# A change to a kernel

A Trainium2 kernel in raw Bass. Each change is traced through the code before it is run; then its result is given, and at the end why.

## The inputs

From the reference program:

~~~python
kernel_name = 'mk_xattn_seq_d2_seqx_r4_15ef7e'
~~~

The reference program's inputs, by name, type and shape:

~~~text
x: float32 [2, 512, 512]
ctx_2048: float32 [2, 1024, 512]
mask_Bx1xSxS2_ff0: float32 [2, 1, 512, 1024]
L0_xattn_Wq: float32 [512, 512]
L0_xattn_bq: float32 [512]
L0_xattn_Wk: float32 [512, 128]
L0_xattn_bk: float32 [128]
L0_xattn_Wv: float32 [512, 128]
L0_xattn_bv: float32 [128]
L0_xattn_Wo: float32 [512, 512]
L0_xattn_bo: float32 [512]
L0_xattn_gamma: float32 [512]
L0_xattn_beta: float32 [512]
L1_xattn_ln1_scale: float32 [512]
L1_xattn_ln1_offset: float32 [512]
L1_xattn_wq1: float32 [512, 2048]
L1_xattn_bq1: float32 [2048]
L1_xattn_wk1: float32 [512, 2048]
L1_xattn_bk1: float32 [2048]
L1_xattn_wv1: float32 [512, 2048]
L1_xattn_bv1: float32 [2048]
L1_xattn_wo1: float32 [2048, 512]
L1_xattn_bo1: float32 [512]
L1_xattn_bias_k1: float32 [1, 1, 16, 128]
L1_xattn_bias_v1: float32 [1, 1, 16, 128]
L1_xattn_ln2_scale: float32 [512]
L1_xattn_ln2_offset: float32 [512]
L1_xattn_wq2: float32 [512, 2048]
L1_xattn_bq2: float32 [2048]
L1_xattn_wk2: float32 [512, 2048]
L1_xattn_bk2: float32 [2048]
L1_xattn_wv2: float32 [512, 2048]
L1_xattn_bv2: float32 [2048]
L1_xattn_wo2: float32 [2048, 512]
L1_xattn_bo2: float32 [512]
L1_xattn_bias_k2: float32 [1, 1, 16, 128]
L1_xattn_bias_v2: float32 [1, 1, 16, 128]
L1_xattn_ln_mlp_scale: float32 [512]
L1_xattn_ln_mlp_offset: float32 [512]
L1_xattn_w_fc1: float32 [512, 2048]
L1_xattn_b_fc1: float32 [2048]
L1_xattn_w_fc2: float32 [2048, 512]
L1_xattn_b_fc2: float32 [512]
~~~

## The kernel

This version passes the check below. Parts that the changes do not touch are left out, as marked.

~~~python
from contextlib import ExitStack
import numpy as np
import concourse.bass as bass
from concourse import mybir
F32 = mybir.dt.float32
F32R = mybir.dt.float32r
BF16 = mybir.dt.bfloat16
F16 = mybir.dt.float16
ALU = mybir.AluOpType
ACT = mybir.ActivationFunctionType
AX = mybir.AxisListType
P = 128
B, L, S, D = 2, 512, 1024, 512
CT, LT, ST = D // P, L // P, S // P
# ... lines 15 to 17 left out
PAIRS = HEADS // 2
F = 2048
FPAIRS = F // 256
SCALE0 = HD ** -0.5
SCALE1 = KD ** -0.5
assert HD == 16
EPS0, EPS1 = 1e-6, 1e-5
Q_ORDER = (0, 0, 1, 1, 0, 2)
K_ORDER = (0, 1, 0, 1, 2, 0)
STACK = HD * len(Q_ORDER)
KVP = KVH // 2
UNIT = 2 * GROUPS
UNITS0 = KVP * LT
STEPS0 = UNITS0 * UNIT
RING = 2 * GROUPS
STEPS = 2 * LT
P_Q = (2, 3, 4, 5)
ROWS_OF_UNIT = (0, 0, 0, 1, 1, 1, 2, 1, 1, 2, 1, 1, 2, 1, 1, 1)
assert sum(ROWS_OF_UNIT) == LAYERS * PAIRS and len(ROWS_OF_UNIT) == UNITS0
U_PROJ0, U_MLP = 6, 2 * FPAIRS
U_B = U_PROJ0 + LT + U_MLP
M_K0, M_K1, M_V, M_START0 = (0, 1), (2, 3), (4, 5), 6
S_Q0, S_Q1, S_V2, S_V3, S_T, M_START = 0, 1, 2, 7, (3, 5, 8, 10), 12
V2, V3, PV0, Q0, K0, OUT0 = 0, 1, 2, 3, (4, 5), (6, 7, 8, 9)
Q1, K1, PV1, OUT1, V, M_PAIR = 10, (11, 13), 12, (14, 15, 16, 17), (18, 19), 20
L_V2, L_V3, L_PV0, L_T0, L_T1, L_OUT0, L_T2, L_T3 = 0, 1, 2, 3, 5, (7, 8, 9, 10), 11, 13
L_K0, L_PV1, L_OUT1, L_K1, L_V, M_LAST = (15, 17), 16, (18, 19, 20, 21), (22, 23), (24, 25), 26
E_V2, E_V3, E_PV0, E_T0, E_T1, E_OUT0, E_T2, E_T3 = 0, 1, 2, 3, 5, (7, 8, 9, 14), 10, 12
E_PV1, E_OUT1, M_END = 15, (16, 17, 18, 19), 20
M_S = [M_START0, M_START0 + M_START - 2 + PAIRS * M_PAIR - M_PAIR + M_LAST]
M_LOOP = [m + M_START - 2 for m in M_S]
M_TAIL = [m + (PAIRS - 1) * M_PAIR for m in M_LOOP]
M_B = M_TAIL[-1] + M_END
RING1 = 4
F_Q0, F_K0, F_Q1, F_K1 = 0, (1, 2), 3, (4, 5)
FS_K0, FS_K1, FS_Q0, FS_Q1 = (0, 1), (2, 3), 4, 5
F_PAIR, V_PAIR = 6, 4
X_LAYER = HEADS - 2
QK_B = 1 + LAYERS * PAIRS + FPAIRS // 2
V_B = LAYERS * PAIRS
VO_B = 2 * LAYERS * PAIRS + FPAIRS
ROWS = 2 + LAYERS
TURNS = 1 + LAYERS
TURN_ORDER = (2, 3, 0, 1)
PASSES = ((0, 0), (0, 1), (1, 0))
def build(nc, d):
    with ExitStack() as ctx:
        sems = {}
# ... lines 66 to 72 stand in the diff
            made = []
            for i in range(n):
                made.append(nc.alloc_sbuf_tensor_at(name if n == 1 else f"{name}{i}", shape, dt, offset=at[0]))
                at[0] += (size + 31) // 32 * 32
            return made[0] if n == 1 else made
        ctxT = sb("ctxT", [P, CT, S], F32R, 2)
        hT = sb("hT", [P, CT, L], F32R, 2)
        aT0 = nc.alloc_sbuf_tensor_at("aT0", [P, KVP, L], F32, offset=at[0] - 2 * CT * L * 4)
        w0o = nc.alloc_sbuf_tensor_at("w0o", [P, KVP, D], F32, offset=at[0] - CT * L * 4)
        bvr = nc.alloc_sbuf_tensor_at("bvr", [LAYERS * PAIRS, 2, 256], F32, offset=at[0])
        x_res = sb("x_res", [P, LT, D], F32)
        row = sb("row", [P, D], F32)
        stg_qk = sb("stg_qk", [P, 2, CT * 256], F32)
        tmp_lo = nc.alloc_sbuf_tensor_at("tmp_lo", [P, 512], F32, offset=at[0])
        stg_vo = sb("stg_vo", [P, 2, D], F32)
        bv_row = sb("bv_row", [P, 256], F32)
        ident = sb("ident", [P, P], F32)
        zero = sb("zero", [P, 1], F32)
        cols = sb("cols", [P, LAYERS * 4 * HEADS], F32)
        lnc = sb("lnc", [P, (LAYERS + 1) * 2 * CT], F32)
        cols0 = sb("cols0", [P, 5], F32)
        cols0q = sb("cols0q", [P, 4], F32)
        ones = sb("ones", [P, P], F32)
        colf = sb("colf", [P, F // P], F32)
        bv0 = sb("bv0", [P, P], F32)
# ... lines 98 to 103 stand in the diff
        v32 = sb("v32", [P, ST, KVH, 2 * HD], F32)
        mask = sb("mask", [P, LT, S], F32)
        loop0 = at[0]
        sm = sb("sm", [P, S], F32, 2)
        p0 = sb("p0", [P, S], F32, 2)
        pt0 = sb("pt0", [P, ST, P], F32, RING)
        small_at = at[0]
        nm0 = sb("nm0", [P, 2], F32)
        z0 = sb("z0", [P, 2, UNIT], F32)
        rz0 = sb("rz0", [P, 2, UNIT], F32)
        r0 = sb("r0", [P, UNIT, HD], F32, 2)
        rb0 = sb("rb0", [P, P], F32, 2)
        small_end = at[0]
        wob = sb("wob", [P, 2, D], F32, 2)
        acc = sb("acc", [P, LAYERS, D], F32)
        ends = [at[0]]
        at[0] = loop0
        w0q = sb("w0q", [P, CT, D], F32R, 2)
        w0kv = sb("w0kv", [P, CT, 256], F32R, 2)
        inputs_at = at[0] + 4096
        at[0] = inputs_at
        st_ctx = sb("st_ctx", [P, CT, S], F32)
        st_x = sb("st_x", [P, CT, L], F32)
        parts_at = at[0]
        st_kv = sb("st_kv", [P, CT, 256], F32)
        ends.append(at[0])
        at[0] = parts_at
        parts = sb("parts", [P, 3, 512], BF16, 3)
# ... lines 132 to 138 stand in the diff
        projected_at = at[0]
        kT = [sb(f"kT{h}_", [P, S], F32R, 2) for h in range(2)]
        qT = [sb(f"qT{h}_", [P, L], F32R, 2) for h in range(2)]
        v = sb("v", [P, ST, 256], F32R, 2)
        p = sb("p", [P, S], F32, 2)
        turned_at = at[0]
        pT = sb("pT", [P, 4, ST * P], F32R, 2)
        pb = sb("pb", [P, 4, ST * P], F32)
        gb = nc.alloc_sbuf_tensor_at("gb", [P, 2, D], F32, offset=at[0] - 4 * ST * P * 4)
        row1 = sb("row1", [P, D], F32)
        nmx = sb("nmx", [P, STEPS], F32)
        nm = sb("nm", [P, STEPS], F32)
        pext = sb("pext", [P, STEPS], F32)
        sums = sb("sums", [P, STEPS], F32)
        z = sb("z", [P, STEPS], F32)
        r = sb("r", [P, STEPS], F32)
        ends.append(at[0])
        at[0] = turned_at
        h_tok = sb("h_tok", [P, LT, D], F32)
        h_fea = sb("h_fea", [P, CT, L], F32)
        at[0] = projected_at
        g = sb("g", [P, L], F32, 2)
        gT = [[sb(f"gT{k}{i}_", [P, L], F32R, 2) for i in range(2)] for k in range(2)]
        at[0] = max(at[0], loop0)
        wo_even = sb("wo_even", [P, 2, D], F32R, 2)
        assert at[0] <= turned_at
        w2 = (wo_even, wo)
        assert max(ends) <= nc.sbuf_usable_end, (max(ends), nc.sbuf_usable_end)
        ps_s = [ctx.enter_context(nc.psum_tensor(f"ps_s{i}", [P, S], F32)) for i in range(2)]
        ps_t = [ctx.enter_context(nc.psum_tensor(f"ps_t{i}", [P, 512], F32)) for i in range(2)]
        ps_m = [ctx.enter_context(nc.psum_tensor(f"ps_m{i}", [P, 512], F32)) for i in range(2)]
        ring1 = [*ps_t, *ps_m]
        scr_k = nc.dram_tensor("scr_k", [2, P, 3, 512], BF16, kind="Internal").ap()
        scr_bv = nc.dram_tensor("scr_bv", [LAYERS * PAIRS, 256], F32, kind="Internal").ap()
        scr_q = nc.dram_tensor("scr_q", [4, P, 3, 512], BF16, kind="Internal").ap()
        const_in = sem("const_in")
        xres_in, kv_in, ctx_in, x_in = sem("xres_in"), sem("kv_in"), [sem(f"ctx_in{c}") for c in range(CT)], sem("x_in")
        mask_in, mask_rest, row_in, rows0_in = sem("mask_in"), sem("mask_rest"), sem("row_in"), sem("rows0_in")
        qk_in, vo_in, bv_in = sem("qk_in"), sem("vo_in"), sem("bv_in")
        scr_k_out, scr_q_out, stack_in, stack_rest = sem("scr_k_out"), sem("scr_q_out"), sem("stack_in"), sem("stack_rest")
        out_done = sem("out_done")
        const_made, zero_made = sem("const_made"), sem("zero_made")
        in_hi = sem("in_hi")
        kv_lo, ctx_lo, x_lo = sem("kv_lo"), sem("ctx_lo"), sem("x_lo")
        cols_scaled = sem("cols_scaled")
        wide_done = sem("wide_done")
        qk_hi, qk_lo, w0q_hi, w0q_lo = sem("qk_hi"), sem("qk_lo"), sem("w0q_hi"), sem("w0q_lo")
        vo_hi, vo_lo = sem("vo_hi"), sem("vo_lo")
# ... lines 187 to 193 left out
        rz0_done = sem("rz0_done")
        pv0_done, r0_done, rb0_filled, rb0_done = sem("pv0_done"), sem("r0_done"), sem("rb0_filled"), sem("rb0_done")
# ... lines 196 to 250 left out
        def _(sp):
# ... lines 252 to 264 left out
            def load_vo(use, src):
                sp.wait_ge(vo_lo, use + 1)
                sp.dma_start(stg_vo[:], src).then_inc(vo_in, 16)
# ... lines 268 to 281 left out
            def batch(b, last):
# ... lines 283 to 314 left out
                def load_wv(f):
                    load_vo(b * VO_B + 2 * f, d["wv"][f, :, :].rearrange("p (s n) -> p s n", s=2))
# ... lines 317 to 363 left out
                        sp.wait_ge(h_lo, CT * (b + 1) * TURNS)
                        load_kv(b + 1)
                    if fp == FPAIRS - 2 and not last:
                        load_ctx(b + 1, range(CT // 2, CT))
                        load_st_x(b + 1)
                if not last:
                    load_w0q(b + 1)
                for lt in range(LT):
                    sp.wait_ge(out_ready, b * LT + lt + 1)
                    sp.dma_start(d["out"][b, :, lt, :], x_res[:, lt, :]).then_inc(out_done, 16)
                sp.wait_ge(out_done, 16 * LT * (b + 1))
                apart()
            for j in range(4):
                sp.sem_inc(moved_in[j], 16)
            load_kv(0)
            load_ctx(0, range(CT // 2, CT))
            for dst, name in ((cols, "cols"), (cols0, "cols0"), (colf, "colf"), (lnc, "lnc"), (bv0, "bv0"),
                              (bvr, "bv")):
                src = d[name]
                sp.dma_start(dst[:], src.partition_broadcast(P) if name == "bv0" else src).then_inc(const_in, 16)
            load_st_x(0)
            load_w0q(0)
            sp.wait_ge(bv_made, 1)
            sp.dma_start(scr_bv, bvr[:, 0, :]).then_inc(bv_out, 16)
            sp.wait_ge(bv_out, 16)
            apart()
            with sp.Fori(0, B - 1) as b:
                batch(b, False)
            batch(B - 1, True)
        @block.gpsimd
        def _(pool):
            nc.gpsimd.memset(zero[:], 0.0).then_inc(zero_made, 1)
            pool.wait_ge(zero_made, 1)
            nc.gpsimd.memset(ones[:], 1.0)
            nc.gpsimd.memset(ident[:], 0.0).then_inc(const_made, 1)
            pool.wait_ge(const_made, 1)
            nc.gpsimd.affine_select(out=ident[:], in_=ident[:], compare_op=ALU.not_equal, fill=1.0, base=0,
                                    pattern=[[-1, P]], channel_multiplier=1).then_inc(const_made, 1)
            pool.sem_inc(proj_lo, 2)
            pool.sem_inc(qk_lo, 2)
            pool.sem_inc(vo_lo, 1)
            pool.sem_inc(moved_lo, 4)
            pool.sem_inc(row_added, 1)
            def lo(out, x, hi):
                return nc.gpsimd.tensor_tensor(out, x, f32(hi), ALU.subtract)
            def lo_qk(use, slot):
                pool.wait_ge(qk_hi, 2 * use + slot + 1)
                flat = [w[:, slot].rearrange("p c n -> p (c n)") for w in wa]
# ... lines 412 to 419 stand in the diff
            def lo_w0(b, use, w):
                staged = stg_qk[:].rearrange("p s (c n) -> p (s c) n", n=D)
                for i in range(CT):
                    if i == 0:
                        pool.wait_ge(w0q_hi, b + 1)
                    else:
                        pool.wait_ge(qk_hi, 2 * use + 2)
                    n = slice(i * P, (i + 1) * P)
                    lo(w[1][:, :, n], staged[:, :, n], w[0][:, :, n]).then_inc(w0q_lo, 1)
                pool.wait_ge(w0q_lo, CT * (b + 1))
                pool.sem_inc(qk_lo, 2)
            def add_row(of=row):
                nc.gpsimd.tensor_tensor(x_res[:], x_res[:], of[:].unsqueeze(1).to_broadcast([P, LT, D]),
                                        ALU.add).then_inc(row_added, 1)
            def lo_turn(k):
                for i in range(2):
                    pool.wait_ge(h_hi, CT * k + i + 1)
                    c = TURN_ORDER[i]
                    lo(hT[1][:, c, :], h_fea[:, c, :], hT[0][:, c, :]).then_inc(h_lo, 1)
                pool.wait_ge(h_lo, CT * (k + 1))
            def lo_kv(b):
                pool.wait_ge(in_hi, b * (CT + 2) + 1)
                lo(w0kv[1][:], st_kv[:], w0kv[0][:]).then_inc(kv_lo, 1)
            def lo_ctx(b, c):
                pool.wait_ge(in_hi, b * (CT + 2) + 1 + c + 1)
                lo(ctxT[1][:, c, :], st_ctx[:, c, :], ctxT[0][:, c, :]).then_inc(ctx_lo, 1)
            lo_w0(0, 0, w0q)
            def batch(b, last):
                def value_rows(f):
                    y, pr = divmod(f, PAIRS)
                    w, at_bias = wob[f % 2], (4 * y + 3) * HEADS + 2 * pr
                    pool.wait_ge(wob_in[f % 2], 16 * (b * PAIRS + f // 2 + 1))
                    nc.gpsimd.tensor_tensor(w[:], w[:], cols[:, at_bias:at_bias + 2].unsqueeze(2)
                                            .to_broadcast([P, 2, D]), ALU.mult).then_inc(wob_scaled, 1)
                    pool.wait_ge(wob_scaled, b * V_B + f + 1)
                    for s in range(2):
                        nc.gpsimd.tensor_tensor(acc[:, y, :], acc[:, y, :], w[:, s, :], ALU.add).then_inc(acc_done, 1)
                        pool.wait_ge(acc_done, (b * V_B + f) * 2 + s + 1)
                u0 = b * UNITS0
                for u in range(UNITS0):
                    if u == 2:
                        pool.wait_ge(xres_in, 16 * (b + 1))
                        pool.wait_ge(row_in, 16 * (2 * b + 1))
                        add_row()
                        pool.wait_ge(acc_in, 16 * (b + 1))
                        pool.wait_ge(const_in, 16 * 6)
                    for i in range(ROWS_OF_UNIT[u]):
                        value_rows(sum(ROWS_OF_UNIT[:u]) + i)
# ... lines 468 to 473 left out
                for y in range(LAYERS):
                    def lo_proj(k):
                        pool.wait_ge(proj_hi, V0 + k + 1)
                        dst = v_tiles(k)
                        lo(dst[1], proj[k % 2][:].rearrange("p (s n) -> p s n", s=2), dst[0]).then_inc(proj_lo, 1)
                    def lo_moved(x, js):
                        for j in js:
                            pool.wait_ge(moved_hi, 4 * x + j + 1)
                            lo(pT[1][:, j, :], f32(pT[1][:, j, :]), pT[0][:, j, :]).then_inc(moved_lo, 1)
# ... lines 483 to 501 left out
                    def pair(pr, first):
                        f = f0 + pr
                        x = x0 + 2 * pr
                        if not first:
# ... lines 506 to 508 left out
                    def body(pr, first):
                        nonlocal V0
                        f, x = pair(pr, first)
                        if not first:
# ... lines 513 to 528 left out
                        body(pr, False)
                    f, x = pair(PAIRS - 1, False)
                    V0 = (b * V_B + f) * V_PAIR
                    for i in range(2):
                        lo_proj(2 + i)
                    lo_o(b * VO_B + 2 * f + 1)
                    for i in range(2):
                        lo_qk(b * QK_B + 2 + f, i)
                    denominators(b * V_B + f, 1)
                    if y + 1 < LAYERS:
                        lo_v(b * VO_B + 2 * f + 2)
                lo_turn(b * TURNS + 2)
                lo_o(b * VO_B + 2 * V_B, w2[0])
                lo_o(b * VO_B + 2 * V_B + 1, w2[1])
                for fp in range(1, FPAIRS - 1):
                    if fp % 2 == 1:
                        lo_qk(b * QK_B + 2 + V_B + fp // 2, 0)
                    lo_o(b * VO_B + 2 * V_B + fp + 1, w2[(fp + 1) % 2])
                    if fp % 2 == 1:
                        lo_qk(b * QK_B + 2 + V_B + fp // 2, 1)
                    if fp == 2:
                        pool.wait_ge(ln_done, (b * 3 + 3) * LT)
                        pool.wait_ge(row_in, 16 * (2 * b + 2))
                    if 2 <= fp < 2 + LT:
                        lt = fp - 2
                        of_row = nc.gpsimd.tensor_tensor(x_res[:, lt, :], x_res[:, lt, :], row[:], ALU.add)
                    if fp == 1 + LT:
                        of_row.then_inc(row_added, 1)
                    if fp == 5 and not last:
                        lo_kv(b + 1)
                        lo_ctx(b + 1, 0)
                if not last:
                    lo_ctx(b + 1, 1)
                    lo_ctx(b + 1, 2)
                    lo_w0(b + 1, (b + 1) * QK_B, w0q)
            with pool.Fori(0, B - 1) as b:
                batch(b, False)
            batch(B - 1, True)
        @block.scalar
        def _(act):
            def copy(out, in_):
                return nc.scalar.activation(out, in_, ACT.Copy)
            def split_w0(use, w, n):
                act.wait_ge(qk_in, 16 * (use + 1))
                staged = stg_qk[:].rearrange("p s (c n) -> p (s c) n", n=D)
                return copy(w[0][:, :, n], staged[:, :, n])
            def split_qk(use, slot):
                act.wait_ge(qk_in, 16 * (use + 1))
# ... lines 577 to 583 stand in the diff
                copy(w[0][:], stg_vo[:]).then_inc(vo_hi, 1)
            def root(k):
                act.wait_ge(var_done, k + 1)
                nc.scalar.activation(lnv[:, 1, :], lnv[:, 0, :], ACT.Sqrt).then_inc(sqrt_done, 1)
            def turn_hi(k):
                for i, c in enumerate(TURN_ORDER):
                    act.wait_ge(h_done, CT * k + i + 1)
                    copy(hT[0][:, c, :], h_fea[:, c, :]).then_inc(h_hi, 1)
            def hi_kv(b):
                act.wait_ge(kv_in, 16 * (b + 1))
                copy(w0kv[0][:], st_kv[:]).then_inc(in_hi, 1)
            def hi_ctx(b, c):
                act.wait_ge(ctx_in[c], 16 * (b + 1))
                copy(ctxT[0][:, c, :], st_ctx[:, c, :]).then_inc(in_hi, 1)
            def hi_x(b):
                act.wait_ge(x_in, 16 * (b + 1))
                nc.scalar.activation(hT[0][:], st_x[:], ACT.Copy, scale=SCALE0).then_inc(in_hi, 1)
            def wide(b, i):
                act.wait_ge(bank_filled, b * U_B + i + 1)
                if i in (3, 4):
                    act.wait_ge(scr_k_out, 32 * (b + 1))
                if i == 5:
                    act.wait_ge(scr_q_out, 16 * (b * 4 + 1))
                nc.scalar.activation(parts[i % 3][:, 0, :], ps_m[i % 2][:], ACT.Identity, scale=1.0,
                                     bias=column0(i)).then_inc(wide_done, 1)
            hi_kv(0)
            for c in range(CT):
                hi_ctx(0, c)
            hi_x(0)
            def batch(b, last):
                act.wait_ge(kv_lo, b + 1)
                act.wait_ge(cols_scaled, 1)
                act.wait_ge(col_done, LAYERS)
                act.wait_ge(mlp_out, b * FPAIRS + 1)
                split_w0(b * QK_B, w0q, slice(0, P)).then_inc(w0q_hi, 1)
                for i in range(2):
                    wide(b, i)
                split_w0(b * QK_B, w0q, slice(P, D)).then_inc(qk_hi, 2)
                for i in range(2, 6):
                    wide(b, i)
                t0 = b * STEPS0
                def exp0(t):
                    u, i = t // UNIT, t % UNIT
                    if t >= 2:
                        act.wait_ge(t0_filled[1], t0 + t - 1)
                    if t % UNIT == 0 and u >= 2:
                        act.wait_ge(rz0_done, b * UNITS0 + u - 1)
# ... lines 631 to 634 left out
                def copied0(t, q):
# ... lines 636 to 638 left out
                    copy(pt0[t % RING][:, 4 * q:4 * q + 4, :], half0(t, q)[:].rearrange("p (s n) -> p s n", s=4))\
# ... lines 640 to 642 left out
                for t in range(STEPS0):
# ... lines 644 to 646 left out
                    if t % UNIT == GROUPS - 1 and t > UNIT:
                        u = t // UNIT - 1
                        act.wait_ge(rb0_filled, b * UNITS0 + u + 1)
                        copy(rb0[u % 2][:], inverse0(u)).then_inc(rb0_done, 1)
                act.wait_ge(rb0_filled, b * UNITS0 + UNITS0)
                copy(rb0[1][:], inverse0(UNITS0 - 1)).then_inc(rb0_done, 1)
                act.wait_ge(row_added, b * ROWS + 2)
                for y in range(LAYERS):
                    act.wait_ge(row1_filled, LAYERS * b + y + 1)
                    copy(rows1[y][:], ps_t[y][:]).then_inc(row1_made, 1)
                for y in range(LAYERS):
                    def hi_proj(n, k):
                        act.wait_ge(m_free, rt + n + RING1 + 1)
                        copy(v_tiles(k)[0], proj[k % 2][:].rearrange("p (s n) -> p s n", s=2)).then_inc(proj_hi, 1)
# ... lines 661 to 670 left out
                    def exp_moved(t, x):
                        act.wait_ge(pb_done, LT * x + t % LT + 1)
                        exp(t)
                    def turned(n, t):
                        for q in range(2):
                            act.wait_ge(m_filled, rt + n + q + 1)
                            copy(turned_in(pT[0], q, t % LT), turned_from(bank1(n + q))).then_inc(t_hi, 1)
                    def hi_moved(x, js):
                        for j in js:
                            act.wait_ge(moved_in[j], 64 * (x + 1) + 16)
                            copy(pT[0][:, j, :], f32(pT[1][:, j, :])).then_inc(moved_hi, 1)
# ... lines 682 to 684 left out
                    def hi_c(n):
                        act.wait_ge(proj_lo, V0 + V_PAIR + 2)
                        act.wait_ge(m_filled, rt + n + 1)
                        copy(cT[0][:], bank1(n)[:]).then_inc(c_hi, 1)
# ... lines 689 to 709 left out
                    v01 = M_V if y == 0 else [M_TAIL[0] + n for n in L_V]
                    hi_proj(v01[0], 0)
                    hi_column(s0 + S_Q0, 0, 0, q_all(0))
                    hi_column(s0 + S_Q1, 0, 1, q_all(1))
                    hi_proj(v01[1], 1)
                    exp(0)
                    exp(1)
                    hi_proj(s0 + S_V2, 2)
                    turned(s0 + S_T[0], 0)
                    turned(s0 + S_T[1], 1)
                    exp(2)
                    exp(3)
                    extra_weights(0)
                    hi_proj(s0 + S_V3, 3)
                    turned(s0 + S_T[2], 2)
                    turned(s0 + S_T[3], 3)
                    exp(4)
                    split_qk(b * QK_B + 2 + f0, 0)
                    exp(5)
                    split_qk(b * QK_B + 2 + f0, 1)
                    def body(pr, first):
                        nonlocal T, V0, rt, at_cols
                        f, x = f0 + pr, x0 + 2 * pr
                        it = b * V_B + f
                        T, V0 = it * STEPS, it * V_PAIR
                        rt = b * M_B + pr * M_PAIR
                        n = M_LOOP[y]
                        at_cols = y * 4 * HEADS + pr * 2 + 2
                        if not first:
                            hi_moved(x - 1, (3,))
                            exp_moved(4, x)
                            hi_proj(n + V2, 2)
                            exp_moved(5, x)
                            hi_proj(n + V3, 3)
                        else:
                            hi_c(n + PV0)
                        exp_moved(6, x)
                        if not first:
                            split_qk(b * QK_B + 2 + f, 0)
                            split_qk(b * QK_B + 2 + f, 1)
                        exp_moved(7, x)
                        extra_weights(1)
                        split_o(b * VO_B + 2 * f + 1)
                        if not first:
                            hi_c(n + PV0)
                        hi_column(n + Q0, 0, 0, q_all(0))
                        hi_column(n + K0[0], 1, 0, k_half(0, 0))
# ... lines 757 to 768 stand in the diff
                        hi_c(n + PV1)
                        exp_moved(11, x + 1)
                        extra_weights(0)
                        hi_column(n + K1[1], 1, 1, k_half(1, 1))
                        hi_moved(x + 1, (0, 1))
                        hi_proj(n + V[0], 0)
                        hi_moved(x + 1, (2,))
                        hi_proj(n + V[1], 1)
                    body(0, True)
                    with act.Fori(1, PAIRS - 1) as pr:
                        body(pr, False)
                    f, x = f0 + PAIRS - 1, x0 + X_LAYER
                    it = b * V_B + f
                    T, V0, rt = it * STEPS, it * V_PAIR, b * M_B
                    n = M_TAIL[y]
                    more = y + 1 < LAYERS
                    at_cols = (y + 1) * 4 * HEADS
                    hi_moved(x - 1, (3,))
                    exp_moved(4, x)
                    hi_proj(n + L_V2, 2)
                    exp_moved(5, x)
                    hi_proj(n + L_V3, 3)
                    split_o(b * VO_B + 2 * f + 1)
                    for i in range(2):
                        split_qk(b * QK_B + 2 + f, i)
                    hi_c(n + (L_PV0 if more else E_PV0))
                    turned(n + (L_T0 if more else E_T0), 4)
                    exp(6)
                    turned(n + (L_T1 if more else E_T1), 5)
                    exp(7)
                    extra_weights(1)
                    if more:
                        split_v(b * VO_B + 2 * f + 2)
                    turned(n + (L_T2 if more else E_T2), 6)
                    turned(n + (L_T3 if more else E_T3), 7)
                    if more:
                        hi_column(n + L_K0[0], 1, 0, k_half(0, 0))
                    hi_c(n + (L_PV1 if more else E_PV1))
                    if more:
                        hi_column(n + L_K0[1], 1, 0, k_half(0, 1))
                root(b * ROWS + 3)
                turn_hi(b * 3 + 2)
                split_o(b * VO_B + 2 * V_B, w2[0])
                def gelu(fp):
                    act.wait_ge(g_lo, (b * FPAIRS + fp) * 2 + 2)
                    for i in range(2):
                        act.wait_ge(bank_filled, b * U_B + U_B - U_MLP + 2 * fp + i + 1)
                        nc.scalar.activation(g[i][:], ps_m[i][:], ACT.Gelu,
                                             bias=colf[:, fp * 2 + i:fp * 2 + i + 1]).then_inc(bank_free, 1)
                    for i in range(2):
                        act.wait_ge(bank_free, b * U_B + U_B - U_MLP + 2 * fp + i + 3)
                        copy(gT[fp % 2][i][0][:], g[i][:]).then_inc(g_hi, 1)
# ... lines 821 to 844 left out
        def _(pe):
# ... lines 846 to 879 left out
            with pe.Fori(0, B) as b:
# ... lines 881 to 972 left out
                        pe.wait_ge(r0_done, u0 + u + 1)
                        nc.tensor.transpose(inverse0(u), r0[u % 2][:].rearrange("p h d -> p (h d)"),
                                            ident[:]).then_inc(rb0_filled, 1)
                for t in range(3):
                    scores0(t)
                turned0(0)
                scores0(3)
                for t in range(1, STEPS0):
                    turned0(t)
                    if t + 3 == STEPS0 // KVP:
                        pe.wait_ge(stack_rest, 16 * 30 * (b + 1))
                    if t + 3 < STEPS0:
                        scores0(t + 3)
                    if t >= GROUPS and t % 2 == 1:
                        for i in (t % GROUPS - 1, t % GROUPS):
                            values0(t // GROUPS * GROUPS - GROUPS, i)
                for i in range(4):
                    values0(STEPS0 - GROUPS, i)
                pe.wait_ge(acc_done, (b + 1) * V_B * 2)
                for y in range(LAYERS):
                    nc.tensor.matmul(ps_t[y][:], ones[:], acc[:, y, :], start=True, stop=True)\
                        .then_inc(row1_filled, 1)
                n0 = nb + U_PROJ0
                pe.wait_ge(w0o_in, 16 * (b + 1))
                for lt in range(LT):
                    pe.wait_ge(a0_done, u0 + UNITS0 - 1 + (lt > 0))
                    free(n0 + lt)
                    for c in range(KVP):
                        mm = nc.tensor.matmul(ps_m[(lt + 1) % 2][:], aT0[:, c, lt * P:(lt + 1) * P], w0o[:, c, :],
                                              start=c == 0, stop=c == KVP - 1)
                    mm.then_inc(bank_filled, 1)
                for y in range(LAYERS):
                    def free1(n):
                        pe.wait_ge(m_free, rt + n + 1)
                    def freed(n):
                        pe.wait_ge(m_free, rt + n + RING1 + 1)
                    def project(n, slot, h, src, tokens):
                        free1(n)
                        passes(bank1(n)[:], lambda x, c: wa[x][:, slot, c, h * P:(h + 1) * P],
                               lambda q, c: src[q][:, c, tokens], CT).then_inc(m_filled, 1)
                    def project_k(n, h, i):
                        project(n, 1, h, ctxT, slice(i * 512, (i + 1) * 512))
                    def project_q(n, h):
                        project(n, 0, h, hT, slice(0, L))
                    def project_v(n, i, halves=(0, 1)):
                        if halves[0] == 0:
                            free1(n)
                        for s in halves:
# ... lines 1021 to 1027 stand in the diff
                        h, lt = t // LT % 2, t % LT
                        if t >= 2:
                            pe.wait_ge(exp_done, T + t - 1)
                        for n in range(2):
                            mm = passes(ps_s[t % 2][:, n * 512:(n + 1) * 512],
                                        lambda x, c: qT[h][x][:, lt * P:(lt + 1) * P],
                                        lambda q, c: kT[h][q][:, n * 512:(n + 1) * 512], 1)
                        mm.then_inc(s_filled, 1)
                    def turned(n, t):
                        pe.wait_ge(exp_done, T + t + 1)
                        for q in range(2):
                            free1(n + q)
                            for s in range(4):
                                st = 4 * q + s
                                mm = nc.tensor.transpose(bank1(n + q)[:, s * P:(s + 1) * P],
                                                         p[t % 2][:, st * P:(st + 1) * P], ident[:])
                            mm.then_inc(m_filled, 1)
                    def values(n, h, x=None):
                        free1(n)
                        out = bank1(n)[:].rearrange("p (t j n) -> p t j n", t=LT, j=4)
                        for st in range(ST):
                            if st % 2 == 0:
                                if h == 0:
                                    pe.wait_ge(proj_lo, V0 + st // 2 + 3)
                                if x is not None and st == 0:
                                    pe.wait_ge(moved_lo, 4 * x + 8)
                            for i, (a, c) in enumerate(PASSES):
                                mm = nc.tensor.matmul(out, v[a][:, st, h * P:(h + 1) * P],
                                                      pT[c][:, :, st * P:(st + 1) * P]
                                                      .rearrange("p j (t n) -> p t j n", t=LT),
                                                      start=st == 0 and i == 0, stop=st == ST - 1 and i == 2)
                        mm.then_inc(m_filled, 1)
                    def output(ns, h, of, lts):
                        freed(of)
                        for n, lt in zip(ns, lts):
                            free1(n)
                            passes(bank1(n)[:], lambda x, c: cT[x][:, lt * P:(lt + 1) * P],
                                   lambda q, c: wo[q][:, h, :], 1).then_inc(m_filled, 1)
                    f0 = y * PAIRS
                    it = b * V_B + f0
                    x0, h0 = (b * LAYERS + y) * X_LAYER, (b * LAYERS + y) * HEADS
                    T, V0, rt = it * STEPS, it * V_PAIR, b * M_B
                    s0 = M_S[y]
                    if y == 0:
                        pe.wait_ge(qk_lo, 2 * (b * QK_B + 1) + 4)
                        pe.wait_ge(row1_made, LAYERS * (b + 1))
                        for i in range(2):
                            project_k(M_K0[i], 0, i)
# ... lines 1076 to 1078 left out
                        pe.wait_ge(vo_lo, b * VO_B + 2)
# ... lines 1080 to 1088 left out
                    for mm in normed([bank1(s0 + S_Q0)[:], bank1(s0 + S_Q1)[:]],
                                     [lambda x, c, h=h: wa[x][:, 0, c, h * P:(h + 1) * P] for h in range(2)],
# ... lines 1091 to 1106 left out
                    def body(pr, first):
# ... lines 1108 to 1112 left out
                        if first:
# ... lines 1114 to 1123 left out
                        if not first:
# ... lines 1125 to 1130 left out
                        pe.wait_ge(vo_lo, b * VO_B + 2 * f + 3)
# ... lines 1132 to 1142 left out
                        pe.wait_ge(vo_lo, b * VO_B + 2 * f + 4)
# ... lines 1144 to 1165 left out
                    pe.wait_ge(vo_lo, b * VO_B + 2 * f + 3)
# ... lines 1167 to 1180 left out
                    if more:
                        for i in range(2):
                            project_k(n + L_K1[i], 1, i)
                        pe.wait_ge(vo_lo, b * VO_B + 2 * f + 4)
# ... lines 1185 to 1188 left out
                def hidden(fp):
# ... lines 1190 to 1193 left out
                    ws = [lambda x, c, i=i: wa[x][:, slot, c, i * P:(i + 1) * P] for i in range(2)]
# ... lines 1195 to 1200 left out
                def product(fp):
                    pe.wait_ge(vo_lo, b * VO_B + 2 * V_B + fp + 2)
# ... lines 1203 to 1216 left out
        def _(dve):
# ... lines 1218 to 1234 left out
            def lo_x(b):
                dve.wait_ge(in_hi, (b + 1) * (CT + 2))
                flat = [t.rearrange("p c n -> p (c n)") for t in (hT[1][:], st_x[:], f32(hT[0][:]))]
                nc.vector.scalar_tensor_tensor(out=flat[0], in0=flat[1], scalar=SCALE0, in1=flat[2],
# ... lines 1239 to 1296 left out
            def batch(b, last):
# ... lines 1298 to 1382 left out
                for y in range(LAYERS):
# ... lines 1384 to 1396 left out
                    def maxima(t):
                        i = t % STEPS
                        dve.wait_ge(s_filled, T + t + 1)
                        nc.vector.tensor_reduce(nmx[:, i:i + 1], ps_s[t % 2][:], AX.X, ALU.max, negate=True)\
                            .then_inc(raw_done, 1)
                        dve.wait_ge(raw_done, T + t + 1)
                        nc.vector.tensor_scalar(nm[:, i:i + 1], nmx[:, i:i + 1], 0.0, SCALE1,
                                                ALU.min, ALU.mult).then_inc(nm_done, 1)
# ... lines 1405 to 1463 left out
                    dve.wait_ge(bv_in, 16 * (it + 1))
                    for i in range(2):
                        add_bv(v01[i], i)
                    lo_column(s0 + S_Q0, FS_Q0, 0, 0, q_all(0))
                    lo_column(s0 + S_Q1, FS_Q1, 0, 1, q_all(1))
                    maxima(0)
                    maxima(1)
                    add_bv(s0 + S_V2, 2)
                    maxima(2)
                    turned(s0 + S_T[0], 0, 0)
                    maxima(3)
                    turned(s0 + S_T[1], 1, 0)
                    add_bv(s0 + S_V3, 3)
                    turned(s0 + S_T[2], 2, 0)
                    turned(s0 + S_T[3], 3, 0)
                    maxima(4)
                    blocks(4, x0)
                    maxima(5)
                    blocks(5, x0)
                    dve.wait_ge(row_added, b * ROWS + 3 + y)
                    apart()
                    def body(pr, first):
                        nonlocal it, F0, T, V0, rt, at_cols
                        f, x = f0 + pr, x0 + 2 * pr
                        it = b * V_B + f
                        F0, T, V0, rt = (it + 1) * F_PAIR, it * STEPS, it * V_PAIR, b * M_B + pr * M_PAIR
                        n = M_LOOP[y]
                        at_cols = y * 4 * HEADS + pr * 2 + 2
                        if first:
                            denominators(0)
                            lo_c(n + PV0, 2 * pr)
                        else:
                            maxima(4)
                            add_bv(n + V2, 2)
                            maxima(5)
                            blocks(4, x)
                            add_bv(n + V3, 3)
                            blocks(5, x)
                        maxima(6)
                        maxima(7)
                        blocks(6, x)
                        blocks(7, x)
                        if not first:
                            denominators(0)
                            lo_c(n + PV0, 2 * pr)
                        lo_column(n + Q0, F_Q0, 0, 0, q_all(0))
                        lo_column(n + K0[0], F_K0[0], 1, 0, k_half(0, 0))
# ... lines 1511 to 1518 stand in the diff
                        maxima(10)
                        blocks(10, x + 1)
                        maxima(11)
                        denominators(1)
                        lo_c(n + PV1, 2 * pr + 1)
                        blocks(11, x + 1)
                        lo_column(n + K1[1], F_K1[1], 1, 1, k_half(1, 1))
                        output([n + o for o in OUT1], 1, range(LT))
                        V0 = (it + 1) * V_PAIR
                        dve.wait_ge(bv_in, 16 * (it + 2))
                        add_bv(n + V[0], 0)
                        add_bv(n + V[1], 1)
                    body(0, True)
                    with dve.Fori(1, PAIRS - 1) as pr:
                        body(pr, False)
                    it = b * V_B + f0 + PAIRS - 1
                    F0, T, V0, rt = (it + 1) * F_PAIR, it * STEPS, it * V_PAIR, b * M_B
                    n = M_TAIL[y]
                    more = y + 1 < LAYERS
                    out0, out1 = ([n + o for o in (L_OUT0 if more else E_OUT0)],
                                  [n + o for o in (L_OUT1 if more else E_OUT1)])
                    at_cols = (y + 1) * 4 * HEADS
                    maxima(4)
                    add_bv(n + L_V2, 2)
                    maxima(5)
                    add_bv(n + L_V3, 3)
                    maxima(6)
                    maxima(7)
                    denominators(0)
                    lo_c(n + (L_PV0 if more else E_PV0), HEADS - 2)
                    turned(n + (L_T0 if more else E_T0), 4, LT * 2)
                    turned(n + (L_T1 if more else E_T1), 5, LT * 2)
                    lts = LT if more else LT - 1
                    output(out0[:lts], 0, range(lts))
                    turned(n + (L_T2 if more else E_T2), 6, LT * 2)
                    turned(n + (L_T3 if more else E_T3), 7, LT * 2)
                    if more:
                        lo_column(n + L_K0[0], FS_K0[0], 1, 0, k_half(0, 0))
                    else:
                        output(out0[lts:], 0, range(lts, LT))
                    denominators(1)
                    lo_c(n + (L_PV1 if more else E_PV1), HEADS - 1)
                    if more:
                        lo_column(n + L_K0[1], FS_K0[1], 1, 0, k_half(0, 1))
                    summed(lambda lt: output(out1[lt:lt + 1], 1, [lt]), m_free, rt + out1[0] + RING1)
                norm(b * ROWS + 3, EPS1)
                tokens_normal()
# ... lines 1566 to 1588 left out
def laid_out(inputs):
# ... lines 1590 to 1606 left out
    qkv = np.stack([np.stack([tiles(w).reshape(P, CT, PAIRS, 256).transpose(2, 0, 1, 3) for w in ws], axis=2)
                    for ws in zip(both("wq"), both("wk"), both("wv"))]).reshape(LAYERS * PAIRS, P, 3, CT * 256)
    w1 = tiles(i["L1_xattn_w_fc1"]).reshape(P, CT, FPAIRS // 2, 2, 256).transpose(2, 0, 3, 1, 4)
    d["wqk"] = np.concatenate([qkv[:, :, 0:2], w1.reshape(FPAIRS // 2, P, 2, CT * 256)])
    d["wv"] = qkv[:, :, 2]
# ... lines 1612 to 1635 left out
~~~

## The check

Each version is built for the chip and then run in the instruction-level simulator with its race detector on. The run must end, and the outputs must be finite and agree with the reference within bounds. A version can fail by a data race, a semaphore race, a deadlock, NaN or inf, wrong values, a read of memory that it has not written, or a refusal by the build. The simulator fills memory that was never written with NaN and refuses most reads of bytes that still belong to an earlier tile.

## Change 1, to the kernel above

~~~diff
--- before.py
+++ after.py
@@ -66,7 +66,7 @@
         def sem(name):
             sems[name] = ctx.enter_context(nc.semaphore(name))
             return sems[name]
-        start = (nc.sbuf_base + 31) // 32 * 32
+        start = (nc.sbuf_base + 127) // 128 * 128
         at = [start]
         def sb(name, shape, dt, n=1):
             size = int(np.prod(shape[1:])) * (2 if dt in (BF16, F16) else 4)
@@ -98,6 +98,7 @@
         stats = sb("stats", [P, LT, 6], F32)
         mean_var = sb("mean_var", [P, LT, 2], F32)
         lnv = sb("lnv", [P, 5, LT], F32)
+        at[0] = (at[0] + 127) // 128 * 128
         region = at[0]
         q_stack = sb("q_stack", [STACK, NH0, L], BF16)
         k_stack = sb("k_stack", [STACK, KVH, S], BF16)
@@ -132,7 +133,10 @@
         assert parts_at >= small_end
         ends.append(at[0])
         at[0] = region
-        wa = sb("wa", [P, 3, CT, 256], F32R, 2)
+        wa = sb("wa", [P, 2, CT, 256], F32R, 2)
+        at[0] += 32
+        wv = sb("wv", [P, CT, 256], F32R, 2)
+        at[0] += 96
         wo = sb("wo", [P, 2, D], F32R, 2)
         proj = sb("proj", [P, 512], F32, 2)
         cT = [nc.alloc_sbuf_tensor_at(f"cT{i}", [P, L], F32R, offset=at[0] - (2 - i) * 2048) for i in range(2)]
@@ -412,8 +416,8 @@
                 lo(flat[1], stg_qk[:, slot, :], flat[0]).then_inc(qk_lo, 1)
             def lo_v(use):
                 pool.wait_ge(vo_hi, use + 1)
-                flat = wa[1][:, 2].rearrange("p c n -> p (c n)"), wa[0][:, 2].rearrange("p c n -> p (c n)")
-                lo(flat[0], stg_vo[:].rearrange("p s n -> p (s n)"), flat[1]).then_inc(vo_lo, 1)
+                flat = [w[:].rearrange("p c n -> p (c n)") for w in wv]
+                lo(flat[1], stg_vo[:].rearrange("p s n -> p (s n)"), flat[0]).then_inc(vo_lo, 1)
             def lo_o(use, w=wo):
                 pool.wait_ge(vo_hi, use + 1)
                 lo(w[1][:], stg_vo[:], w[0][:]).then_inc(vo_lo, 1)
@@ -577,7 +581,7 @@
                 copy(wa[0][:, slot].rearrange("p c n -> p (c n)"), stg_qk[:, slot, :]).then_inc(qk_hi, 1)
             def split_v(use):
                 act.wait_ge(vo_in, 16 * (use + 1))
-                copy(wa[0][:, 2].rearrange("p c n -> p (c n)"), stg_vo[:].rearrange("p s n -> p (s n)"))\
+                copy(wv[0][:].rearrange("p c n -> p (c n)"), stg_vo[:].rearrange("p s n -> p (s n)"))\
                     .then_inc(vo_hi, 1)
             def split_o(use, w=wo):
                 act.wait_ge(vo_in, 16 * (use + 1))
@@ -757,12 +761,14 @@
                         if not first:
                             hi_moved(x, (0,))
                         hi_column(n + K0[1], 1, 0, k_half(0, 1))
-                        hi_moved(x, (0, 1, 2) if first else (1, 2, 3))
+                        hi_moved(x, (0, 1) if first else (1, 2, 3))
                         exp_moved(8, x + 1)
                         hi_column(n + Q1, 0, 1, q_all(1))
                         if first:
+                            hi_moved(x, (2,))
+                        exp_moved(9, x + 1)
+                        if first:
                             hi_moved(x, (3,))
-                        exp_moved(9, x + 1)
                         split_v(b * VO_B + 2 * f + 2)
                         hi_column(n + K1[0], 1, 1, k_half(1, 0))
                         exp_moved(10, x + 1)
@@ -1021,7 +1027,7 @@
                             st = 2 * i + s
                             mm = passes(bank1(n)[:, s * 256:(s + 1) * 256],
                                         lambda x, c: ctxT[x][:, c, st * P:(st + 1) * P],
-                                        lambda q, c: wa[q][:, 2, c, :], CT)
+                                        lambda q, c: wv[q][:, c, :], CT)
                         if halves[-1] == 1:
                             mm.then_inc(m_filled, 1)
                     def scores(t):
@@ -1511,8 +1517,8 @@
                         lo_column(n + K0[1], F_K0[1], 1, 0, k_half(0, 1))
                         output([n + o for o in OUT0], 0, range(LT))
                         maxima(8)
+                        maxima(9)
                         lo_column(n + Q1, F_Q1, 0, 1, q_all(1))
-                        maxima(9)
                         blocks(8, x + 1)
                         lo_column(n + K1[0], F_K1[0], 1, 1, k_half(1, 0))
                         blocks(9, x + 1)
~~~

### Trace

**1. The hunks, in diff order.**
- `start`: the SBUF base is rounded to 128 bytes instead of 32.
- `region`: rounded up to 128.
- `wa` shrinks from 3 slots to 2; 32 bytes of gap; new pair `wv`; 96 bytes of gap; `wo` and everything after it moves.
- Pool `lo_v`: operands move from `wa[..][:, 2]` to `wv`.
- Scalar `split_v`: same move, for the hi half.
- Scalar first body: `hi_moved(x, (2,))` goes behind the Q1 column, and `hi_moved(x, (3,))` goes behind `exp_moved(9, ..)`.
- PE `project_v`: reads `wv[q][:, c, :]`.
- Vector body: `maxima(9)` goes ahead of `lo_column(n + Q1, ..)`.

**2. Constants.** `sum(ROWS_OF_UNIT)` is 16 and its length is 16, so `KVP` = 4 and `KVH` = 8. With 512 columns and `HD` = 16, `NH0` is 32 and `GROUPS` is 4. `F` = 2048 gives `FPAIRS` = 8. `UNIT` = 8 and `STEPS0` = 128. `LAYERS` 2, `PAIRS` 8 and `HEADS` 16 fit `acc`, `rows1` and the assert.

**3. Space, in bytes from `start`.** ctxT 32768, hT 49152, x_res 57344, row 59392, stg_qk 67584, stg_vo 71680, bv_row 72704, ident 73216, zero 73248, cols 73760, lnc 73856, cols0 73888, cols0q 73920, ones 74432, colf 74496, bv0 75008, stats 75104, mean_var 75136, lnv 75232. The new rounding gives `region` = 75264.
From `region`: wa 16384, gap 16416, wv 24608, gap 24704, wo 32896, proj 36992 (`projected_at`), kT 53376, qT 61568, v 77952, p 86144 (`turned_at`), pT 118912, pb 135296, row1 137344, six 32-byte tiles 137536. The other ends are acc 137376, st_kv 131072 and parts 136192.
The total is `start` + 212800, formerly `start` + 212640. The Trainium skill gives about 208 KiB usable, which is 212992 bytes. That leaves 192 bytes, enough for `start` of 0 or 128. The base is not printed, so a base above 128 would trip the assert if the limit is exactly 212992. This stays a small open risk.

**4. The inner asserts.** `parts_at` is 126976 against `small_end` 125088, both unmoved. `wo_even` starts at max(49280, 73728) and ends at 81920, which is at most 86144. Both hold.

**5. Who writes `wv` before its first read?** Hi: `copy(wv[0][:]...)` increments `vo_hi`. Lo: `lo(flat[1], stg_vo, flat[0])` waits `vo_hi` and increments `vo_lo`. PE waits `vo_lo` at `b * VO_B + 2`, which the initial `sem_inc(vo_lo, 1)` plus one `lo_v` meets. `flat[0]` is `wv[0]`, the hi part, and `flat[1]` is `wv[1]`; the subtraction order is the old one. The shape [P, 4, 256] flattens to 1024, equal to `stg_vo` flattened. PE reads `wv[q][:, c, :]`, [128, 256], as F32R in SBUF: legal, and starts are multiples of 32 bytes. The printed uses of `wa` name only slots 0 and 1.

**6. Do the new `wa`/`wv` bytes meet live `q_stack` bytes?** `q_stack` is [0, 32768), 1024 per head. `wa[1]` now ends at 16384 instead of reaching 24576, and `wv[0]` moves up to [16416, 20512). `wv[1]` crosses 32 bytes into head 24, which is read in the last units. An early `split_v` inside phase 0 would hurt. The scalar stream prints a wait `rb0_filled >= b * UNITS0 + UNITS0` before the layers; PE issues that transpose after the scores, and the Trainium skill says matmuls complete in program order. The scalar lines between are partly left out, but nothing printed puts `split_v` before that wait. `wo[1]` also now reaches 128 bytes into `k_stack` head 0, which is dead sooner than the `q_stack` bytes `wo` already covered.

**7. Boundaries that used to be exact.** `h_fea` ended at 102400 = `inputs_at`; now it is [94336, 102528), so `h_fea[:, 3, 480:512]` shares bytes with `st_ctx[:, 0, 0:32]`. Can the next batch's context land while `h_fea` lives? `sp.wait_ge(h_lo, CT * (b + 1) * TURNS)` stands before `load_kv(b + 1)`: 12 in batch 0, all three turns. The printed `load_ctx` covers chunks 2 and 3 and comes later still; the load of chunk 0 is left out. It cannot come before attention ends, since `pT` covers the same bytes. For the current batch, `pt0` at [90112, 122880) already overwrote `st_ctx` in phase 0, so its readers were ordered before then.

**8. `gT` against `v32`.** `gT[1][1][1]` is now [47232, 49280), and `v32` starts at 49152. Could `v32` for the next batch be written while the last `gT` is read? PE runs `pe.Fori(0, B)` with no peeled last batch, so its projection for b+1 comes after `product(7)`. Any `v32` write fed by that projection is ordered behind it. A constant fill of `v32` would stand in left-out Vector lines; a fill during the MLP is the one way this overlap could bite, and no printed line shows it.

**9. Other moved edges.** `gb` [118912, 123008) now touches `nm0`, `z0` and `rz0`, used in the next batch's phase 0. It already shared bytes with `st_x`, loaded at `fp == FPAIRS - 2`, so it must be dead earlier. `qT[0][1]` and `mask` meet by 128 bytes, while `v` and `qT[1]` already lay in `mask`. `kT[1][0]` enters the first 128 bytes of `v32` after phase 0. `pT`, `h_tok` and `h_fea` moved together. `nmx` still lies inside the end of `acc`, read before `row1_filled`. `cT` still equals `proj`.

**10. Scalar and Vector reorder: can they wait in a circle?** Scalar: exp 8, Q1 column, moved 2, exp 9, moved 3. `exp(9)` needs `maxima(9)`, which needs `s_filled` for 9; PE `scores(9)` waits `exp_done >= T + 8`, exp 7. `exp_moved(9)` waits `pb_done >= 4(x+1) + 2`, one above the count for exp 8. A count of 4x+3 for exp 6 must be met before block 6, so there is a head start, and the wait for 9 likely needs at most block 7. Block 7 precedes `maxima(8)`. Neither needs `moved_hi` for chunk 3.
`moved_lo >= 4x + 8` is wanted by the h=1 values, ring entry 12. If PE put `scores(9)` behind those values, a cycle would close. Those lines are left out, but the printed Vector order has `maxima(10)` and `maxima(11)` before `lo_c(n + PV1)`, and scalar has `exp_moved(10)` before `hi_c(n + PV1)`, consistent with scores 9 coming first.

**11. `maxima(9)` before the Q1 lo column.** Q1 is ring entry 10; PE needs entry 6 freed, done by `output(OUT0)` earlier. Entry 10 is next wanted free by entry 14, OUT1, after scores 9. `raw_done` still counts 8, 9, 10, and each `maxima` waits its own `raw_done`. `F_Q1`, `F_K1` keep their order, as do the `m_free` increments. `moved_hi` still counts 0, 1, 2, 3. Holding back moved 2 and 3 only delays writes of `pT[0]`, whose previous reader ended before `hi_c(n + PV0)`.

**12. Weighing.** The riskiest new accesses are the 128-byte meetings of `h_fea` with `st_ctx`, guarded by the `h_lo` wait before the next loads, and of `gT` with `v32`, guarded by the single PE loop. What remains is the tight space, a hidden early fill, and the hidden PE place of `scores(9)`. No printed line carries any of them to a failure, so the forecast is a pass.

Verdict before the run: it passes the check (chance of passing: 77 in 100).

### Result

The version failed with a data race.

~~~text
RaceCondition: Single-core race (core 0)
WRITE(gb_135) without proper synchronization with prior op READ(z0_91) which is DVE instruction #452, but this WRITE is only synchronized with DVE instructions through #451. The current op is SDMA packets on HWDGE queue of SP (qSPDynamicHW) engines 0,1,2,3,4,5,6,7,8,9,10,11,12,13,14,15 (#93 on engine 0).
Prior Instruction I-13909 : DVE Reciprocal wait:S[r0_done]>=14 out=[dt.float32@rz0_92_set+8:[[16, 128], [1, 8]]] in=[dt.float32@z0_91_set+8:[[16, 128], [1, 8]]]  update:S[rz0_done]++1
Current Instruction I-316 :  SP DMACopy wait:S[pv0_done]>=32 out=[dt.float32@gb_135_set:[[1024, 128], [1, 1024]]] in=[dt.float32@in_rows0_set:[[0, 128], [1, 1024]]] queue=qSPDynamicHW mode=Copy oob_is_err=True cce_op=AluOpType.bypass single_packet=False ant_dge_precooked=True  update:S[rows0_in]+=16
~~~

## Trying a fix

The message sets the DMA write of `gb`, which waits `pv0_done` >= 32, against the DVE `Reciprocal` of `z0`, instruction 452, which waits `r0_done` >= 14; the write is ordered only behind DVE 451. Step 9 of the trace found the meeting of `gb` with `z0` and wrongly excused it. From `region`, `z0` is [122912, 122976) and `gb` is [118912, 123008). The 32- and 96-byte gaps moved `gb` by 128; it used to end at `small_at`, 122880. The repair must end `gb` there again. Placing it from `small_at` does so and keeps the gaps; its first 128 bytes then lie in the tail of `pT[1]`, which attention writes after the likely only use of `gb`, the norm ahead of attention. Step 8 shows the same slip: `gT[1][1][1]` enters `v32` by 128 bytes. Starting `g` 128 bytes lower ends `gT` at 49152 again.

~~~diff
--- before.py
+++ after.py
@@ -149,5 +149,5 @@
         pT = sb("pT", [P, 4, ST * P], F32R, 2)
         pb = sb("pb", [P, 4, ST * P], F32)
-        gb = nc.alloc_sbuf_tensor_at("gb", [P, 2, D], F32, offset=at[0] - 4 * ST * P * 4)
+        gb = nc.alloc_sbuf_tensor_at("gb", [P, 2, D], F32, offset=small_at - 2 * D * 4)
         row1 = sb("row1", [P, D], F32)
         nmx = sb("nmx", [P, STEPS], F32)
@@ -161,5 +161,5 @@
         h_tok = sb("h_tok", [P, LT, D], F32)
         h_fea = sb("h_fea", [P, CT, L], F32)
-        at[0] = projected_at
+        at[0] = projected_at - 128
         g = sb("g", [P, L], F32, 2)
         gT = [[sb(f"gT{k}{i}_", [P, L], F32R, 2) for i in range(2)] for k in range(2)]
~~~

`gb` becomes [118784, 122880) and no longer meets `nm0`, `z0` or `rz0`; `gT` ends where `v32` starts. Space totals stay the same. Among the new meetings are `gb` with the tail of `pT[1]` and `g[0]` with the tail of `cT[1]`, both separated by whole phases of dependent work. The first fault may have hidden another: `h_fea` over `st_ctx`, or `wv[1]` over head 24 of `q_stack`, where the guarding lines are partly left out. Chance of passing: 79 in 100.

The patched version passed the check.

The run confirms that ending `gb` at `small_at` clears the race; no chip run was made. It cures the fault and gives up nothing of the change. "`gT[1][1][1]` enters `v32` by 128 bytes" is false: it is [55424, 57472) and entered `mask`, at 57344, where `gT` now ends. "Must" is too strong: moving `nm0`, `z0` and `rz0` clear of `gb`, or a wait that orders the write of `gb` behind their last uses, would also serve. The `g` hunk was not tested alone. The safety of `pT[1]`'s tail rests on left-out lines; `h_fea` over `st_ctx` stays.

## Why change 1 failed

The deciding rule comes from the message: a write must be ordered after the prior read of the same bytes. Before the change no such order was needed, because `gb` and `nm0` only abutted. The wait on `pv0_done`, by its name and count, likely covers the last reads of `pt0`, a phase-0 tile that `gb` touched then; it does not cover the `Reciprocal`'s read of `z0` that the message names.

A chip could be harmed (not run): the bytes are really shared, and the Trainium skill's overview calls unsynced access to the same memory a real hazard.

The trace in hindsight. Step 9 went wrong. It looked only at "the next batch's phase 0" and closed on `st_x`, concluding "it must be dead earlier". That concerns the end of `gb`'s life. Its first write, against phase 0 of the same batch, was never tested. The declarations of `gb` and `small_at` were enough to raise that question.

The sums 212800 in all, `small_end` 125088 and `parts_at` 126976 hold. Steps 4 and 8 miscounted `gT`: it is four pairs of 2048-byte tiles after `g`, so it spanned [41088, 57472). The first argument of the `max` in step 4 is therefore 57472, not 49280; its result 73728 stands. `gT` already covered all of `v32` before the change, and its new meeting was with the first 128 bytes of `mask`. Step 8 tested the wrong tile, and the try repeated its count. No wait for the `mask` load was looked for, and step 12 left this overlap out of the ranking.

The further overlaps of 128 bytes or less in steps 6 and 7, and that of `gT` with `mask`, were real as arithmetic, and no run shows a fault from them. The patched version removes the one of `gT` with `mask`, since `g` now starts at 36864. It keeps `wv[1]` over the first bytes of `q_stack` head 24, `wo[1]` over `k_stack`, and `h_fea` over `st_ctx`, and it passed with them.

To carry over. When padding shifts one of several overlaid SBUF layouts, list each pair of tiles that used to be disjoint and now overlaps, pairs that abutted exactly first of all. For each, find what orders the first write of one behind the last read or write of the other, in the same batch as well as in the next.
